# A change to a kernel

A Trainium2 kernel in Tile for eight cores. Each change is traced through the code before it is run; then its result is given, and at the end why.

## The inputs

From the reference program:

~~~python
kernel_name = 'mk_decoder_preln_d1_seqx_r4_095a4c'
~~~

The reference program's inputs, by name, type and shape, before any split over the cores:

~~~text
x: bfloat16 [4, 1024, 256]
ctx_1024: bfloat16 [4, 77, 256]
L0_attn_qkv_w: bfloat16 [768, 256]
L0_attn_qkv_b: bfloat16 [768]
L0_attn_out_w: bfloat16 [256, 256]
L0_attn_out_b: bfloat16 [256]
L0_xattn_Wq: bfloat16 [256, 256]
L0_xattn_bq: bfloat16 [256]
L0_xattn_Wk: bfloat16 [256, 256]
L0_xattn_bk: bfloat16 [256]
L0_xattn_Wv: bfloat16 [256, 256]
L0_xattn_bv: bfloat16 [256]
L0_xattn_Wo: bfloat16 [256, 256]
L0_xattn_bo: bfloat16 [256]
L0_ffn_W_router: bfloat16 [256, 8]
L0_ffn_b_router: bfloat16 [8]
L0_ffn_W1: bfloat16 [8, 256, 1024]
L0_ffn_b1: bfloat16 [8, 1024]
L0_ffn_W2: bfloat16 [8, 1024, 256]
L0_ffn_b2: bfloat16 [8, 256]
~~~

## The kernel

This version passes the check below. Lines that stand in the diff are not repeated here, as marked.

~~~python
import ml_dtypes
import numpy as np
import concourse.bass as bass
from concourse import mybir
from concourse.kernels.custom_comms.mesh import tile_mesh_allgather_device
from contextlib import ExitStack
BF = mybir.dt.bfloat16
F32 = mybir.dt.float32
AF = mybir.ActivationFunctionType
OP = mybir.AluOpType
AX = mybir.AxisListType
D, H, DH = 256, 16, 16
S, SQ, CTX = 1024, 512, 77
NE, FF = 8, 1024
I32 = mybir.dt.int32
PSUM = bass.MemoryType.PSUM
CHUNKS = ((0, 256), (256, 256))
def input_shard_spec():
    return {
        "x": (("core_a", "core_b"), None, None),
        "ctx_1024": (("core_a", "core_b"), None, None),
    }
def _tables():
    il = np.arange(128)
    q = np.zeros((128, SQ))
    kown = np.zeros((128, SQ))
    koth = np.zeros((2, 128, SQ))
    for j in range(4):
        for qb in range(4):
            sl = slice(128 * qb, 128 * qb + 128)
            q[32 * j + 16 + qb, sl] = 1
            q[32 * j + 20 + qb, sl] = 1
            q[32 * j + 24 + qb, sl] = il
            for lb in range(4):
                kl = slice(128 * lb, 128 * lb + 128)
                for tab, dist in ((kown, lb - qb), (koth[0], lb + 4 - qb), (koth[1], lb - 4 - qb)):
                    s = np.sign(dist)
                    tab[32 * j + 16 + qb, kl] = -4 * 128 * abs(dist)
                    tab[32 * j + 20 + qb, kl] = -4 * s * il
                    tab[32 * j + 24 + qb, kl] = 4 * s
        kown[32 * j + 28 : 32 * j + 30] = 1
        koth[:, 32 * j + 28 : 32 * j + 30] = 1
    slope = np.zeros((128, 4))
    for t in range(4):
        for j in range(4):
            slope[32 * j + 16 : 32 * j + 28, t] = 0.5 ** (4 * t + j)
            slope[32 * j + 28 : 32 * j + 32, t] = 1
    dist = np.abs(il[:, None] - il[None, :]).astype(np.float32)
    selb = np.zeros((128, 4))
    for j in range(4):
        selb[32 * j + 16, j] = 1
    return q, kown, koth, slope, dist, selb
def kernel(tc, ins, outs):
    nc = tc.nc
    ins = {k: v[:] for k, v in ins.items()}
    out = outs[0][:].rearrange("b s d -> (b s) d")
    bf = lambda a: np.ascontiguousarray(a).astype(ml_dtypes.bfloat16)
    tq, tko, tkx, tslope, tdist, tselb = _tables()
    c_id = nc.inline_tensor(bf(np.eye(128)), name="c_id")
    c_q = nc.inline_tensor(bf(tq), name="c_q")
    c_ko = nc.inline_tensor(bf(tko), name="c_ko")
    c_kx = nc.inline_tensor(bf(tkx), name="c_kx")
    c_sl = nc.inline_tensor(tslope.astype(np.float32), name="c_sl")
    c_selb = nc.inline_tensor(bf(tselb), name="c_selb")
    def nosync(a, b):
        tc.add_manual_dep(a.ins, b.ins.name, mybir.DependencyInfo(mybir.DependencyClass.NoSync, mybir.DependencyReason.DATA), reason="order")
    def sync(a, b):
        tc.add_manual_dep(a.ins, b.ins.name, mybir.DependencyInfo(mybir.DependencyClass.Sync, mybir.DependencyReason.DATA), reason="order")
    with ExitStack() as es:
        cst = es.enter_context(tc.tile_pool(name="cst", bufs=1))
        wk = es.enter_context(tc.tile_pool(name="wk", bufs=2))
# ... lines 72 to 77 stand in the diff
            return ps2.tile(shape, dt, name=name, tag="sp")
        def pt(shape, dt, name):
            return ps1.tile(shape, dt, name=name, tag="ps1")
        def ac(shape, dt, name):
            return ps1.tile(shape, dt, name=name, tag="acc")
        flip = [0]
        def mix(shape, dt, name):
            flip[0] ^= 1
            return (pt if flip[0] else ac)(shape, dt, name)
        def order(insts):
            for a, b in zip(insts, insts[1:]):
                nosync(b, a)
            return insts[-1]
        xt = C([128, 8, D], BF, "xt")
        wqkv = C([128, 6, D], BF, "wqkv")
        ident = C([128, 128], BF, "ident")
        qtab = C([128, SQ], BF, "qtab")
        ktab = C([128, 2, SQ], BF, "ktab")
        slope = C([128, 4], F32, "slope")
        x = ins["x"]
        half = nc.sync.snap(nc.sync.partition_id() % 2)
        last_sp = order([
            nc.sync.dma_start(xt[:, 0:4, :], x[0, bass.ds(half * 512, 512), :].rearrange("(t p) d -> p t d", p=128)),
            nc.sync.dma_start(xt[:, 4:8, :], x[0, bass.ds((1 - half) * 512, 512), :].rearrange("(t p) d -> p t d", p=128)),
            nc.sync.dma_start(ktab[:, 1, :], c_kx[bass.ds(half, 1)].rearrange("o p s -> p (o s)")),
        ])
        order([
            nc.scalar.dma_start(ident[:], c_id[:]),
            nc.scalar.dma_start(wqkv[:], ins["L0_attn_qkv_w"].rearrange("(i p) d -> p i d", p=128)),
            nc.scalar.dma_start(qtab[:], c_q[:]),
            nc.scalar.dma_start(ktab[:, 0, :], c_ko[:]),
        ])
        rq = C([128, 128], BF, "rq")
        nc.vector.memset(rq[0:32, :], 0.0)
        qb = ins["L0_attn_qkv_b"].rearrange("(t j w e) -> t j w e", t=4, j=4, w=3)
        disti = C([128, 128], I32, "disti")
        dist = C([128, 128], F32, "dist")
        last_pool = order([
            nc.gpsimd.iota(disti[:], [[1, 128]], base=0, channel_multiplier=-1),
            nc.gpsimd.dma_start(rq[0:4, :].rearrange("t (j e) -> t j e", j=4)[:, :, 0:16], qb[:, :, 0, :]),
            nc.gpsimd.dma_start(slope[:], c_sl[:]),
            nc.gpsimd.dma_start(rq[4:8, :].rearrange("t (j e) -> t j e", j=4)[:, :, 0:16], qb[:, :, 2, :]),
        ])
        di = nc.vector.scalar_tensor_tensor(dist[:], disti[:], -1.0, disti[:], OP.mult, OP.max)
        wqT = C([128, 2, H, 32], BF, "wqT")
        wkT = C([128, 2, H, 32], BF, "wkT")
        wvT = C([128, 2, H, DH], BF, "wvT")
        vaug = C([128, 8, H, 32], BF, "vaug")
        nc.gpsimd.memset(wqT[:, :, :, 16:32], 0.0)
        nc.gpsimd.memset(wkT[:, :, :, 16:32], 0.0)
        nc.gpsimd.memset(vaug[:, :, :, 16:32], 1.0)
        mhalf = C([128, 4], F32, "mhalf")
        nc.vector.memset(mhalf[:], -0.5)
        def rsqrt(mv, n, tag):
            y = wk.tile([128, n], F32, name=tag + "y", tag="rs_y")
# ... lines 133 to 139 stand in the diff
                a = nc.vector.bn_stats(st[:, i, :], src(i))
                if after is not None:
                    nosync(a, after)
            for i in range(n):
                nc.vector.bn_aggr(mv[:, i, :], st[:, i, :])
            rs = rsqrt(mv, n, name)
            if "s" in norm:
                nb = wk.tile([128, n], F32, name=name + "_nb", tag="ln_nb")
                nc.vector.scalar_tensor_tensor(nb[:], mv[:, :, 0], -1.0, rs[:], OP.mult, OP.mult)
            xn = wk.tile([128, n, D], BF, name=name + "_xn", tag="ln_xn")
            last = None
            for j, e in enumerate(evac):
                p = ps([128, 2, 256], BF, name + "_T")
                for k in range(2):
                    i = 2 * j + k
                    if norm[i] == "v":
                        last = nc.vector.tensor_scalar(xn[:, i, :], src(i), mv[:, i, 0:1], rs[:, i : i + 1], OP.subtract, OP.mult)
# ... lines 157 to 173 stand in the diff
        ex = C([128, H, 128], BF, "ex")
        def ex_heads(t):
            for h in range(4 * t, 4 * t + 4):
                nc.scalar.activation(ex[:, h, :], dist[:], AF.Exp, scale=-(0.5**h))
        ex_heads(0)
# ... lines 179 to 185 stand in the diff
            nc.scalar.copy(wvT[:, c], pv[:, :, 2, :])
# ... lines 187 to 193 stand in the diff
        kT = C([128, 4, 2, 512], BF, "kT")
        xnT = C([128, 2, S], BF, "xnT")
# ... lines 196 to 221 stand in the diff
        outb1 = C([1, D], BF, "outb1")
        brb = C([128, NE], BF, "brb")
        bo1 = C([1, D], BF, "bo1")
        woutr = C([128, 2, D], BF, "woutr")
        xw = {n: C([128, 2, D], BF, "x" + n) for n in ("Wq", "Wk", "Wv", "Wo")}
        ctxr = C([CTX, D], BF, "ctxr")
        wrt = C([128, 2, NE], BF, "wrt")
        b2t = C([NE, D], BF, "b2t")
        ones1 = C([1, 128], BF, "ones1")
        nc.gpsimd.memset(ones1[:], 1.0)
        w1 = C([128, NE, 2, FF], BF, "w1")
        w2 = C([128, NE, 8, D], BF, "w2")
        cols_in = [(rows[64 + 2 * i : 66 + 2 * i, :], ins["L0_xattn_" + n].rearrange("(c f) -> c f", f=128)) for i, n in enumerate(("bq", "bk", "bv"))]
        order([last_sp] + [nc.sync.dma_start(d, s) for d, s in [
            (woutr[:], ins["L0_attn_out_w"].rearrange("(c p) d -> p c d", p=128)),
            (xw["Wo"][:], ins["L0_xattn_Wo"].rearrange("(c p) d -> p c d", p=128)),
            (ctxr[:], ins["ctx_1024"][0]),
            (xw["Wk"][:], ins["L0_xattn_Wk"].rearrange("(c p) d -> p c d", p=128)),
            (xw["Wq"][:], ins["L0_xattn_Wq"].rearrange("(c p) d -> p c d", p=128)),
            (xw["Wv"][:], ins["L0_xattn_Wv"].rearrange("(c p) d -> p c d", p=128)),
            (bo1[:], ins["L0_xattn_bo"].partition_broadcast(1)),
            (outb1[:], ins["L0_attn_out_b"].partition_broadcast(1)),
            (rows[0:64, :], ins["L0_ffn_b1"].rearrange("e (c f) -> (e c) f", f=128)),
        ] + cols_in])
        def late_loads(after):
            ld = [
                (selb[:], c_selb[:]),
                (brb[:], ins["L0_ffn_b_router"].partition_broadcast(128)),
                (wrt[:], ins["L0_ffn_W_router"].rearrange("(c p) e -> p c e", p=128)),
                (b2t[:], ins["L0_ffn_b2"]),
            ]
            for e in range(NE):
                ld.append((w1[:, e], ins["L0_ffn_W1"][e].rearrange("(c p) f -> p c f", p=128)))
                ld.append((w2[:, e], ins["L0_ffn_W2"][e].rearrange("(c p) d -> p c d", p=128)))
            prev = None
            for d, s in ld:
                a = nc.sync.dma_start(d, s)
                sync(a, after)
                if prev is not None:
                    nosync(a, prev)
                prev = a
        woT = C([128, 4, 2, 128], BF, "woT")
        xWoT = C([128, 2, D], BF, "xWoT")
        gT = C([128, 2, CTX], BF, "gT")
        kbr = C([1, CTX], BF, "kbr")
        vo = C([CTX, D], BF, "vo")
        outr = C([1, D], BF, "outr")
        cols = C([128, 72], F32, "cols")
        colsb = C([128, 72], BF, "colsb")
        b1c = lambda e, f: cols[:, e * 8 + f : e * 8 + f + 1]
        bqc = lambda c: colsb[:, 64 + c : 65 + c]
        bkc = lambda c: colsb[:, 66 + c : 67 + c]
        bvc = lambda c: colsb[:, 68 + c : 69 + c]
        def late_weights(pt, cp):
            wop = C([128, 2, 4, 4, 32], BF, "wop")
            nc.gpsimd.memset(wop[:], 0.0)
            for c in range(2):
                nc.gpsimd.tensor_copy(wop[:, c, :, :, 0:16], woutr[:, c, :].rearrange("p (t j e) -> p t j e", t=4, j=4))
# ... lines 280 to 308 stand in the diff
            nT = C([128, 2, D], BF, "nT")
            uvec = C([128, 2], BF, "uvec")
            wvec = C([128, 2], F32, "wvec")
            for lw, rw, dst in ((xw["Wk"], xw["Wq"], mT), (xw["Wv"], xWoT, nT)):
# ... lines 313 to 439 stand in the diff
        def middle(q0, Q, ps, norm):
            t0, nt = q0 // 128, Q // 128
            rs = res[:, t0 : t0 + nt, :]
            p = ps([128, nt, D], F32, "op")
# ... lines 444 to 451 stand in the diff
            layernorm(lambda i: res[:, t0 + i, :], nt, "ln2", ps, norm, "v", xn2T[:])
            yield
            p = ps([128, nt, CTX], F32, "xs")
# ... lines 455 to 462 stand in the diff
            px = wk.tile([128, nt, CTX], BF, name="px")
            ls = wk.tile([128, nt], F32, name="ls")
            for i in range(nt):
                nc.scalar.activation(px[:, i, :], p[:, i, :], AF.Exp, bias=nm[:, i : i + 1], scale=1.0 / 16, accum_out=ls[:, i : i + 1])
            nc.vector.reciprocal(ls[:], ls[:])
            for i in range(nt):
                nc.vector.tensor_scalar(px[:, i, :], px[:, i, :], ls[:, i : i + 1], None, OP.mult)
# ... lines 470 to 484 stand in the diff
            yield
# ... lines 486 to 492 stand in the diff
            nm = wk.tile([128, nt], F32, name="nm2")
            ee = wk.tile([128, nt, NE], F32, name="ee")
            s2 = wk.tile([128, nt], F32, name="s2")
            wmb = wk.tile([128, nt, NE], BF, name="wmb")
            for i in range(nt):
                nc.vector.max(m8[:, i, :], lg[:, i, :])
            nc.vector.tensor_scalar(nm[:], m8[:, :, 0], -1.0, None, OP.mult)
            for i in range(nt):
                nc.scalar.activation(ee[:, i, :], lg[:, i, :], AF.Exp, bias=nm[:, i : i + 1])
                nc.vector.scalar_tensor_tensor(wm[:, t0 + i, :], lg[:, i, :], m8[:, i, 1:2], ee[:, i, :], OP.is_ge, OP.mult, accum_out=s2[:, i : i + 1])
            nc.vector.reciprocal(s2[:], s2[:])
            for i in range(nt):
                nc.vector.tensor_scalar(wm[:, t0 + i, :], wm[:, t0 + i, :], s2[:, i : i + 1], None, OP.mult)
            nc.vector.tensor_copy(wmb[:], wm[:, t0 : t0 + nt, :])
# ... lines 507 to 519 stand in the diff
            tts = range(q0 // 128, (q0 + Q) // 128)
            g = 512 // Q
            for e in range(NE):
                hT = wk.tile([128, 8, Q], BF, name="hT")
                for f0 in range(0, 8, 2):
# ... lines 525 to 531 stand in the diff
                            nc.scalar.activation(hT[:, f, :], p[:, i, :], AF.Relu, bias=b1c(e, f))
                        else:
                            nc.vector.tensor_scalar(hT[:, f, :], p[:, i, :], b1c(e, f), 0.0, OP.add, OP.max)
                    yield
# ... lines 536 to 542 stand in the diff
        def gather(q0, Q, k):
            nt = Q // 128
            mine = C([128, nt * D], BF, "mine%d" % k)
            every = C([128, 8, nt * D], BF, "every%d" % k)
            nc.vector.tensor_copy(mine[:], res[:, q0 // 128 : q0 // 128 + nt, :].rearrange("p t d -> p (t d)"))
            tile_mesh_allgather_device(tc, every[:], mine[:], "R p f -> S p R f", replica_groups=[list(range(8))])
            o = out.rearrange("(r t p) d -> p r t d", r=8, p=128)
# ... lines 550 to 582 stand in the diff
        pull(ga, 999)
        gather(*CHUNKS[0], 0)
        pull(experts(*CHUNKS[1], big), 999)
        gather(*CHUNKS[1], 1)
~~~

## The check

Each version is built for the chip and then run in the instruction-level simulator with its race detector on. The run must end, and the outputs must be finite and agree with the reference within bounds. A version can fail by a data race, a semaphore race, a deadlock, NaN or inf, wrong values, a read of memory that it has not written, or a refusal by the build. The simulator fills memory that was never written with NaN and refuses most reads of bytes that still belong to an earlier tile. Tile gives a tile its slot at its first write; tiles of one tag take their slots in the order in which the code first writes them, while other ready work may be reordered; a deadlock over slots is found when the kernel is built.

## Change 1, to the kernel above

~~~diff
--- before.py
+++ after.py
@@ -72,6 +72,20 @@
         pp = es.enter_context(tc.tile_pool(name="pp", bufs=8))
         ps2 = es.enter_context(tc.tile_pool(name="ps2", bufs=3, space=PSUM))
         ps1 = es.enter_context(tc.tile_pool(name="ps1", bufs=1, space=PSUM))
+        class Te:
+            chain = False
+            last = None
+            def _do(self, f, a, k):
+                i = f(*a, **k)
+                if self.chain and self.last is not None:
+                    nosync(i, self.last)
+                self.last = i if self.chain else None
+                return i
+            def matmul(self, *a, **k):
+                return self._do(nc.tensor.matmul, a, k)
+            def transpose(self, *a, **k):
+                return self._do(nc.tensor.transpose, a, k)
+        te = Te()
         def C(shape, dt, name):
             return cst.tile(shape, dt, name=name)
         def big(shape, dt, name):
@@ -133,7 +147,7 @@
             nc.vector.tensor_scalar(y[:], mv[:, :, 1], 1e-5, None, OP.add)
             nc.gpsimd.tensor_tensor(y[:], y[:], mhalf[:, 0:n], OP.pow)
             return y
-        def layernorm(src, n, name, ps, norm, evac, dstT, after=None, first=None):
+        def layernorm_steps(src, n, name, ps, norm, evac, dstT, after=None, first=None):
             st = wk.tile([128, n, 6], F32, name=name + "_st", tag="ln_st")
             mv = wk.tile([128, n, 2], F32, name=name + "_mv", tag="ln_mv")
             for i in range(n):
@@ -157,17 +171,21 @@
                     else:
                         nc.scalar.activation(xn[:, i, :], src(i), AF.Identity, bias=nb[:, i : i + 1], scale=rs[:, i : i + 1])
                     for c in range(2):
-                        t = nc.tensor.transpose(p[:, c, 128 * k : 128 * k + 128], xn[:, i, 128 * c : 128 * c + 128], ident[:])
+                        t = te.transpose(p[:, c, 128 * k : 128 * k + 128], xn[:, i, 128 * c : 128 * c + 128], ident[:])
                         if first is not None:
                             nosync(t, first)
                 (nc.vector.tensor_copy if e == "v" else nc.scalar.copy)(dstT[:, :, 256 * j : 256 * j + 256], p[:])
-            return xn, last
+                yield last
+        def layernorm(*a, **k):
+            for last in layernorm_steps(*a, **k):
+                pass
+            return last
         warm = C([128, 512], BF, "warm")
         nc.vector.memset(warm[:], 1.0)
         def warm_up(n, after=None):
             wps = ac([128, 512], F32, "wps")
             for _ in range(n):
-                m = nc.tensor.matmul(wps[:], warm[:, 0:128], warm[:], start=True, stop=True)
+                m = te.matmul(wps[:], warm[:, 0:128], warm[:], start=True, stop=True)
                 if after is not None:
                     nosync(m, after)
         warm_up(6)
@@ -179,7 +197,7 @@
         for c in range(2):
             p = big([128, 6 * 128], BF, "wT")
             for i in range(6):
-                nc.tensor.transpose(p[:, 128 * i : 128 * i + 128], wqkv[:, i, 128 * c : 128 * c + 128], ident[:])
+                te.transpose(p[:, 128 * i : 128 * i + 128], wqkv[:, i, 128 * c : 128 * c + 128], ident[:])
             pv = p[:].rearrange("p (h w e) -> p h w e", h=H, w=3)
             nc.scalar.copy(wqT[:, c, :, 0:16], pv[:, :, 0, :])
             nc.scalar.copy(wkT[:, c, :, 0:16], pv[:, :, 1, :])
@@ -187,7 +205,7 @@
         qcol = C([128, 4], F32, "qcol")
         vcolb = C([128, 4], BF, "vcolb")
         p = pt([128, 32], BF, "rqT")
-        rqt = nc.tensor.transpose(p[:], rq[0:32, :], ident[0:32, 0:32])
+        rqt = te.transpose(p[:], rq[0:32, :], ident[0:32, 0:32])
         nc.scalar.copy(qcol[:], p[:, 0:4])
         nc.scalar.copy(vcolb[:], p[:, 4:8])
         qT = C([128, 4, SQ], BF, "qT")
@@ -196,26 +214,19 @@
         def prep_q(t, lo=0, n=512, ps=None):
             p = (ps or pt)([128, n], F32, "qp")
             for c in range(2):
-                nc.tensor.matmul(p[:], wqT[:, c, 4 * t : 4 * t + 4, :].rearrange("p h e -> p (h e)"), xnT[:, c, lo : lo + n], start=c == 0, stop=c == 1)
+                te.matmul(p[:], wqT[:, c, 4 * t : 4 * t + 4, :].rearrange("p h e -> p (h e)"), xnT[:, c, lo : lo + n], start=c == 0, stop=c == 1)
             nc.vector.scalar_tensor_tensor(qT[:, t, lo : lo + n], p[:], qcol[:, t : t + 1], qtab[:, lo : lo + n], OP.add, OP.add)
         def prep_k(t, hf, lo=0, n=512, ps=None):
             p = (ps or pt)([128, n], F32, "kp")
             for c in range(2):
-                nc.tensor.matmul(p[:], wkT[:, c, 4 * t : 4 * t + 4, :].rearrange("p h e -> p (h e)"), xnT[:, c, 512 * hf + lo : 512 * hf + lo + n], start=c == 0, stop=c == 1)
+                te.matmul(p[:], wkT[:, c, 4 * t : 4 * t + 4, :].rearrange("p h e -> p (h e)"), xnT[:, c, 512 * hf + lo : 512 * hf + lo + n], start=c == 0, stop=c == 1)
             nc.vector.scalar_tensor_tensor(kT[:, t, hf, lo : lo + n], ktab[:, hf, lo : lo + n], slope[:, t : t + 1], p[:], OP.mult, OP.add)
         def prep_v(kb, ps=None, cp=None):
             p = (ps or pt)([128, 2, 256], F32, "vp")
             for i in range(2):
                 for c in range(2):
-                    nc.tensor.matmul(p[:, i, :], xnT[:, c, 128 * (kb + i) : 128 * (kb + i) + 128], wvT[:, c].rearrange("p h e -> p (h e)"), start=c == 0, stop=c == 1)
+                    te.matmul(p[:, i, :], xnT[:, c, 128 * (kb + i) : 128 * (kb + i) + 128], wvT[:, c].rearrange("p h e -> p (h e)"), start=c == 0, stop=c == 1)
             (cp or nc.vector.tensor_copy)(vaug[:, kb : kb + 2, :, 0:16], p[:].rearrange("p i (h e) -> p i h e", h=H))
-        def prep_vv(kb):
-            p = big([128, 4, 256], F32, "vp2")
-            for i in range(4):
-                for c in range(2):
-                    nc.tensor.matmul(p[:, i, :], xnT[:, c, 128 * (kb + i) : 128 * (kb + i) + 128], wvT[:, c].rearrange("p h e -> p (h e)"), start=c == 0, stop=c == 1)
-            for h, cp in ((0, nc.vector.tensor_copy), (2, nc.scalar.copy if kb == 0 else nc.vector.tensor_copy)):
-                cp(vaug[:, kb + h : kb + h + 2, :, 0:16], p[:, h : h + 2, :].rearrange("p i (h e) -> p i h e", h=H))
         rows = C([128, 128], BF, "rows")
         nc.vector.memset(rows[:], 0.0)
         selb = C([128, 4], BF, "selb")
@@ -280,29 +291,29 @@
             p = pt([128, 4, 256], BF, "wT2")
             for t in range(4):
                 for i in range(2):
-                    nc.tensor.transpose(p[:, t, 128 * i : 128 * i + 128], wop[:, i, t].rearrange("p j e -> p (j e)"), ident[:])
+                    te.transpose(p[:, t, 128 * i : 128 * i + 128], wop[:, i, t].rearrange("p j e -> p (j e)"), ident[:])
             cp(woT[:].rearrange("p t c o -> p t (c o)"), p[:])
             yield
             p = pt([1, D], F32, "obp")
             for t in range(4):
-                nc.tensor.matmul(p[:], vcolb[:, t : t + 1], woT[:, t].rearrange("p c o -> p (c o)"), start=t == 0, stop=t == 3)
+                te.matmul(p[:], vcolb[:, t : t + 1], woT[:, t].rearrange("p c o -> p (c o)"), start=t == 0, stop=t == 3)
             nc.vector.tensor_tensor(outr[:], p[:], outb1[:], OP.add)
             yield
             p = pt([128, 128], BF, "rowsT")
-            nc.tensor.transpose(p[:], rows[:], ident[:])
+            te.transpose(p[:], rows[:], ident[:])
             cp(cols[:], p[:, 0:72])
             cp(colsb[:], p[:, 0:72])
             yield
             p = pt([128, 2, 256], BF, "wT2")
             for c in range(2):
                 for i in range(2):
-                    nc.tensor.transpose(p[:, c, 128 * i : 128 * i + 128], xw["Wo"][:, i, 128 * c : 128 * c + 128], ident[:])
+                    te.transpose(p[:, c, 128 * i : 128 * i + 128], xw["Wo"][:, i, 128 * c : 128 * c + 128], ident[:])
             cp(xWoT[:], p[:])
             yield
             ctxT = C([128, 2, CTX], BF, "ctxT")
             p = pt([128, 2, CTX + 1], BF, "ctxp")
             for c in range(2):
-                nc.tensor.transpose(p[:, c, 0:CTX], ctxr[:, 128 * c : 128 * c + 128], ident[0:CTX, 0:CTX])
+                te.transpose(p[:, c, 0:CTX], ctxr[:, 128 * c : 128 * c + 128], ident[0:CTX, 0:CTX])
             cp(ctxT[:], p[:, :, 0:CTX])
             yield
             mT = C([128, 2, D], BF, "mT")
@@ -313,127 +324,138 @@
                 p = pt([128, 2, D], F32, "mp")
                 for a in range(2):
                     for c in range(2):
-                        nc.tensor.matmul(p[:, a, :], lw[:, c, 128 * a : 128 * a + 128], rw[:, c, :], start=c == 0, stop=c == 1)
+                        te.matmul(p[:, a, :], lw[:, c, 128 * a : 128 * a + 128], rw[:, c, :], start=c == 0, stop=c == 1)
                 cp(dst[:], p[:])
                 yield
             p = pt([128, 4], F32, "up")
             for a in range(2):
                 for c in range(2):
-                    nc.tensor.matmul(p[:, a : a + 1], xw["Wk"][:, c, 128 * a : 128 * a + 128], bqc(c), start=c == 0, stop=c == 1)
+                    te.matmul(p[:, a : a + 1], xw["Wk"][:, c, 128 * a : 128 * a + 128], bqc(c), start=c == 0, stop=c == 1)
             for a in range(2):
                 for c in range(2):
-                    nc.tensor.matmul(p[:, 2 + a : 3 + a], xw["Wq"][:, c, 128 * a : 128 * a + 128], bkc(c), start=c == 0, stop=c == 1)
+                    te.matmul(p[:, 2 + a : 3 + a], xw["Wq"][:, c, 128 * a : 128 * a + 128], bkc(c), start=c == 0, stop=c == 1)
             cp(uvec[:], p[:, 0:2])
             cp(wvec[:], p[:, 2:4])
             yield
             p = pt([128, 2, CTX], F32, "gp")
             for a in range(2):
                 for c in range(2):
-                    nc.tensor.matmul(p[:, a, :], mT[:, c, 128 * a : 128 * a + 128], ctxT[:, c, :], start=c == 0, stop=c == 1)
+                    te.matmul(p[:, a, :], mT[:, c, 128 * a : 128 * a + 128], ctxT[:, c, :], start=c == 0, stop=c == 1)
             for a in range(2):
                 nc.vector.tensor_scalar(gT[:, a, :], p[:, a, :], wvec[:, a : a + 1], None, OP.add)
             yield
             p = pt([1, CTX], F32, "kbp")
             for c in range(2):
-                nc.tensor.matmul(p[:], uvec[:, c : c + 1], ctxT[:, c, :], start=c == 0, stop=c == 1)
+                te.matmul(p[:], uvec[:, c : c + 1], ctxT[:, c, :], start=c == 0, stop=c == 1)
             cp(kbr[:], p[:])
             yield
             c2 = C([1, D], BF, "c2")
             p = pt([1, D], F32, "c2p")
             for c in range(2):
-                nc.tensor.matmul(p[:], bvc(c), xWoT[:, c, :], start=c == 0, stop=c == 1)
+                te.matmul(p[:], bvc(c), xWoT[:, c, :], start=c == 0, stop=c == 1)
             nc.vector.tensor_tensor(c2[:], p[:], bo1[:], OP.add)
             yield
             p = pt([CTX, D], F32, "vop")
             for c in range(2):
-                nc.tensor.matmul(p[:], ctxT[:, c, :], nT[:, c, :], start=c == 0, stop=False)
-            nc.tensor.matmul(p[:], ones1[:, 0:CTX], c2[:], start=False, stop=True)
+                te.matmul(p[:], ctxT[:, c, :], nT[:, c, :], start=c == 0, stop=False)
+            te.matmul(p[:], ones1[:, 0:CTX], c2[:], start=False, stop=True)
             cp(vo[:], p[:])
             yield
         warm_up(7, rqt)
-        _, ln_a = layernorm(lambda i: xt[:, i, :], 4, "ln1a", mix, "vvvv", "vs", xnT[:, :, 0:512], after=di, first=rqt)
+        ln_a = layernorm(lambda i: xt[:, i, :], 4, "ln1a", mix, "vvvv", "vs", xnT[:, :, 0:512], after=di, first=rqt)
         prep_q(0, ps=pt)
         prep_k(0, 0, ps=ac)
         def ln_other():
-            layernorm(lambda i: xt[:, 4 + i, :], 4, "ln1b", pt, "svsv", "sv", xnT[:, :, 512:1024], after=ln_a)
+            return layernorm_steps(lambda i: xt[:, 4 + i, :], 4, "ln1b", pt, "vvvv", "vv", xnT[:, :, 512:1024], after=ln_a)
         attT = C([128, 4, SQ], BF, "attT")
-        chain = [None]
-        def pe_block(insts):
-            if chain[0] is not None:
-                nosync(insts[0], chain[0])
-            chain[0] = insts[-1]
-        def attention(q0, Q, hooks):
-            nk = 512 // Q
-            nb = 8 // nk
-            batches = [(t, b) for t in range(4) for b in range(nb)]
-            live = {}
-            accs = {}
-            def scores(n):
-                t, b = batches[n]
-                sps = [big([128, 2, nk, Q], F32, "sp") for _ in range(2)]
-                mm = []
-                for kk in range(nk):
-                    kb = b * nk + kk
-                    for j in range(4):
-                        r = 32 * j
-                        mm.append(nc.tensor.matmul(sps[j // 2][:, j % 2, kk, :], kT[r : r + 32, t, kb // 4, 128 * (kb % 4) : 128 * (kb % 4) + 128], qT[r : r + 32, t, q0 : q0 + Q], start=True, stop=True, skip_group_check=True))
-                pe_block(mm)
-                live[n] = sps
-            def exps(n):
-                t, b = batches[n]
-                out = []
-                for pr, sp in enumerate(live[n]):
-                    pe = pp.tile([128, 2, nk, Q], BF, name="pe")
-                    a = nc.scalar.activation(pe[:], sp[:], AF.Exp, scale=0.25)
-                    for kk in range(nk):
-                        kb = b * nk + kk
-                        o = 128 * kb - q0
-                        if 0 <= o < Q:
-                            h0 = 4 * t + 2 * pr
-                            nc.gpsimd.tensor_tensor(pe[:, :, kk, o : o + 128], pe[:, :, kk, o : o + 128], ex[:, h0 : h0 + 2, :], OP.mult)
-                    out.append(pe)
-                live[n] = out
-                return a
-            def pv(n):
-                t, b = batches[n]
-                if b == 0:
-                    accs[t] = ps1.tile([128, Q], F32, name="acc", tag="acc")
-                acc = accs[t]
-                pes = live.pop(n)
-                mm = []
-                for kk in range(nk):
-                    kb = b * nk + kk
-                    for j in range(4):
-                        mm.append(nc.tensor.matmul(acc[32 * j : 32 * j + 32, :], vaug[:, kb, 4 * t + j, :], pes[j // 2][:, j % 2, kk, :], start=kb == 0, stop=kb == 7, skip_group_check=True))
-                pe_block(mm)
-                if b == nb - 1:
-                    finish(t)
-            def finish(t):
-                acc = accs.pop(t)
-                oraw = wk.tile([128, Q], BF, name="oraw")
-                nc.vector.tensor_copy(oraw[:], acc[:])
-                nq = Q // 128
-                p = pt([128, Q + 4 * nq], F32, "lb")
-                for i in range(nq):
-                    nc.tensor.matmul(p[:, Q + 4 * i : Q + 4 * i + 4], oraw[:, 128 * i : 128 * i + 128], selb[:], start=True, stop=True)
-                rl = wk.tile([128, nq, 4], F32, name="rl")
-                nc.vector.tensor_scalar(rl[:].rearrange("p n j -> p (n j)"), p[:, Q : Q + 4 * nq], 1e-30, 0.0, OP.subtract, OP.max)
-                rlb = wk.tile([128, nq, 4, 32], BF, name="rlb")
-                nc.vector.reciprocal(rl[:], rl[:])
-                nc.vector.tensor_copy(rlb[:], rl[:].unsqueeze(3).to_broadcast([128, nq, 4, 32]))
-                for i in range(nq):
-                    nc.tensor.matmul(p[:, 128 * i : 128 * i + 128], rlb[:, i].rearrange("p j e -> p (j e)"), ident[:], start=True, stop=True)
-                nc.vector.tensor_tensor(attT[:, t, q0 : q0 + Q], oraw[:], p[:, 0:Q], OP.mult)
+        N = 32
+        batches = [(ch, t, b) for ch in range(2) for t in range(4) for b in range(4)]
+        live = {}
+        accs = {}
+        oraws = {}
+        def scores(n):
+            ch, t, b = batches[n]
+            q0 = 256 * ch
+            sps = [big([128, 2, 2, 256], F32, "sp") for _ in range(2)]
+            for kk in range(2):
+                kb = 2 * b + kk
+                for j in range(4):
+                    r = 32 * j
+                    te.matmul(sps[j // 2][:, j % 2, kk, :], kT[r : r + 32, t, kb // 4, 128 * (kb % 4) : 128 * (kb % 4) + 128], qT[r : r + 32, t, q0 : q0 + 256], start=True, stop=True, skip_group_check=True)
+            live[n] = sps
+        def exps(n):
+            ch, t, b = batches[n]
+            out = []
+            for pr, sp in enumerate(live[n]):
+                pe = pp.tile([128, 2, 2, 256], BF, name="pe")
+                a = nc.scalar.activation(pe[:], sp[:], AF.Exp, scale=0.25)
+                for kk in range(2):
+                    o = 128 * (2 * b + kk) - 256 * ch
+                    if 0 <= o < 256:
+                        h0 = 4 * t + 2 * pr
+                        (nc.gpsimd, nc.vector)[pr].tensor_tensor(pe[:, :, kk, o : o + 128], pe[:, :, kk, o : o + 128], ex[:, h0 : h0 + 2, :], OP.mult)
+                out.append(pe)
+            live[n] = out
+            return a
+        def pv(n):
+            ch, t, b = batches[n]
+            if b == 0:
+                accs[0] = ps1.tile([128, 2, 256], F32, name="acc", tag="acc")
+            acc = accs[0]
+            pes = live.pop(n)
+            for kk in range(2):
+                kb = 2 * b + kk
+                for j in range(4):
+                    te.matmul(acc[32 * j : 32 * j + 32, 0, :], vaug[:, kb, 4 * t + j, :], pes[j // 2][:, j % 2, kk, :], start=kb == 0, stop=kb == 7, skip_group_check=True)
+            if b == 3:
+                oraw = wk.tile([128, 256], BF, name="oraw")
+                nc.vector.tensor_copy(oraw[:], acc[:, 0, :])
+                oraws[4 * ch + t] = oraw
+        def dummy(n):
+            for _ in range(n):
+                te.matmul(accs[0][:, 1, :], warm[:, 0:128], warm[:, 0:256], start=True, stop=True, skip_group_check=True)
+        def norm_a(g):
+            p = pt([128, 8], F32, "lp")
+            for i in range(2):
+                te.matmul(p[:, 4 * i : 4 * i + 4], oraws[g][:, 128 * i : 128 * i + 128], selb[:], start=True, stop=True)
+            rl = wk.tile([128, 8], F32, name="rl")
+            nc.vector.tensor_scalar(rl[:], p[:], 1e-30, 0.0, OP.subtract, OP.max)
+            nc.vector.reciprocal(rl[:], rl[:])
+            rlb = wk.tile([128, 2, 4, 32], BF, name="rlb")
+            nc.vector.tensor_copy(rlb[:], rl[:].rearrange("p (n j) -> p n j", n=2).unsqueeze(3).to_broadcast([128, 2, 4, 32]))
+            oraws[g] = (oraws[g], rlb)
+        def norm_b(g):
+            oraw, rlb = oraws.pop(g)
+            p = pt([128, 256], F32, "rb")
+            for i in range(2):
+                te.matmul(p[:, 128 * i : 128 * i + 128], rlb[:, i].rearrange("p j e -> p (j e)"), ident[:], start=True, stop=True)
+            ch, t = divmod(g, 4)
+            nc.vector.tensor_tensor(attT[:, t, 256 * ch : 256 * ch + 256], oraw[:], p[:], OP.mult)
+        def attention(first, main, dum):
+            te.chain = True
             scores(0)
-            for n in range(len(batches)):
-                if n + 1 < len(batches):
+            for n in range(N + 2):
+                if n < N:
+                    a = exps(n)
+                    if n == 0:
+                        late_loads(a)
+                if n >= 6 and n % 4 == 2:
+                    norm_a(n // 4 - 1 if n < N + 2 else 7)
+                if n >= 7 and n % 4 == 3:
+                    norm_b(n // 4 - 1)
+                for f in first.get(n, ()):
+                    f()
+                if n >= 2:
+                    pv(n - 2)
+                for f in main.get(n, ()):
+                    f()
+                if n + 1 < N:
+                    if n >= 2:
+                        dummy(dum(n))
                     scores(n + 1)
-                a = exps(n)
-                if n >= 1:
-                    pv(n - 1)
-                for f in hooks.get(n, ()):
-                    f(a)
-            pv(len(batches) - 1)
+            te.chain = False
+            norm_a(7)
+            norm_b(7)
         res = C([128, 4, D], F32, "res")
         wm = C([128, 4, NE], F32, "wm")
         xn3T = C([128, 2, SQ], BF, "xn3T")
@@ -444,8 +466,8 @@
             for i in range(nt):
                 tsl = slice(q0 + 128 * i, q0 + 128 * i + 128)
                 for t in range(4):
-                    nc.tensor.matmul(p[:, i, :], attT[:, t, tsl], woT[:, t].rearrange("p c o -> p (c o)"), start=t == 0, stop=False)
-                nc.tensor.matmul(p[:, i, :], ones1[:], outr[:], start=False, stop=True)
+                    te.matmul(p[:, i, :], attT[:, t, tsl], woT[:, t].rearrange("p c o -> p (c o)"), start=t == 0, stop=False)
+                te.matmul(p[:, i, :], ones1[:], outr[:], start=False, stop=True)
                 nc.vector.tensor_tensor(res[:, t0 + i, :], p[:, i, :], xt[:, t0 + i, :], OP.add)
             yield
             xn2T = wk.tile([128, 2, Q], BF, name="xn2T")
@@ -455,8 +477,8 @@
             for i in range(nt):
                 tsl = slice(128 * i, 128 * i + 128)
                 for c in range(2):
-                    nc.tensor.matmul(p[:, i, :], xn2T[:, c, tsl], gT[:, c, :], start=c == 0, stop=False)
-                nc.tensor.matmul(p[:, i, :], ones1[:, 0:128], kbr[:], start=False, stop=True)
+                    te.matmul(p[:, i, :], xn2T[:, c, tsl], gT[:, c, :], start=c == 0, stop=False)
+                te.matmul(p[:, i, :], ones1[:, 0:128], kbr[:], start=False, stop=True)
             nm = wk.tile([128, nt], F32, name="nm")
             nc.vector.tensor_reduce(nm[:], p[:], AX.X, OP.max)
             nc.vector.tensor_scalar(nm[:], nm[:], -1.0 / 16, None, OP.mult)
@@ -470,15 +492,15 @@
             yield
             p = ps([CTX, nt, 128], BF, "pxT")
             for i in range(nt):
-                nc.tensor.transpose(p[:, i, :], px[:, i, :], ident[:])
+                te.transpose(p[:, i, :], px[:, i, :], ident[:])
             pxT = wk.tile([CTX, nt, 128], BF, name="pxTs")
             nc.vector.tensor_copy(pxT[:], p[:])
             yield
             p = ps([128, nt, D], F32, "xo")
             for i in range(nt):
                 for c in range(2):
-                    nc.tensor.matmul(p[:, i, :], xn2T[:, c, 128 * i : 128 * i + 128], xWoT[:, c, :], start=c == 0, stop=False)
-                nc.tensor.matmul(p[:, i, :], pxT[:, i, :], vo[:], start=False, stop=True)
+                    te.matmul(p[:, i, :], xn2T[:, c, 128 * i : 128 * i + 128], xWoT[:, c, :], start=c == 0, stop=False)
+                te.matmul(p[:, i, :], pxT[:, i, :], vo[:], start=False, stop=True)
                 nc.vector.tensor_tensor(res[:, t0 + i, :], p[:, i, :], res[:, t0 + i, :], OP.add)
             yield
             layernorm(lambda i: res[:, t0 + i, :], nt, "ln3", ps, norm, "v", xn3T[:, :, q0 : q0 + Q])
@@ -486,7 +508,7 @@
             p = ps([128, nt, NE], F32, "lg")
             for i in range(nt):
                 for c in range(2):
-                    nc.tensor.matmul(p[:, i, :], xn3T[:, c, q0 + 128 * i : q0 + 128 * i + 128], wrt[:, c, :], start=c == 0, stop=c == 1)
+                    te.matmul(p[:, i, :], xn3T[:, c, q0 + 128 * i : q0 + 128 * i + 128], wrt[:, c, :], start=c == 0, stop=c == 1)
             lg = wk.tile([128, nt, NE], F32, name="lgs")
             nc.vector.tensor_tensor(lg[:], p[:], brb[:].unsqueeze(1).to_broadcast([128, nt, NE]), OP.add)
             m8 = wk.tile([128, nt, 8], F32, name="m8")
@@ -507,13 +529,13 @@
             yield
             p = ps([NE, nt, 128], BF, "wmp")
             for i in range(nt):
-                nc.tensor.transpose(p[:, i, :], wmb[:, i, :], ident[:])
+                te.transpose(p[:, i, :], wmb[:, i, :], ident[:])
             wmT = wk.tile([NE, nt, 128], BF, name="wmT")
             nc.vector.tensor_copy(wmT[:], p[:])
             yield
             p = ps([128, nt, D], F32, "b2p")
             for i in range(nt):
-                nc.tensor.matmul(p[:, i, :], wmT[:, i, :], b2t[:], start=True, stop=True)
+                te.matmul(p[:, i, :], wmT[:, i, :], b2t[:], start=True, stop=True)
             nc.vector.tensor_tensor(rs, p[:], rs, OP.add)
             yield
         def experts(q0, Q, ps):
@@ -525,7 +547,7 @@
                     p = ps([128, 2, Q], F32, "hp")
                     for i in range(2):
                         for c in range(2):
-                            nc.tensor.matmul(p[:, i, :], w1[:, e, c, 128 * (f0 + i) : 128 * (f0 + i) + 128], xn3T[:, c, q0 : q0 + Q], start=c == 0, stop=c == 1)
+                            te.matmul(p[:, i, :], w1[:, e, c, 128 * (f0 + i) : 128 * (f0 + i) + 128], xn3T[:, c, q0 : q0 + Q], start=c == 0, stop=c == 1)
                     for i in range(2):
                         f = f0 + i
                         if i and ps is not pt:
@@ -536,7 +558,7 @@
                 p = ps([128, 2, D], F32, "yp")
                 for i, tt in enumerate(tts):
                     for f in range(8):
-                        nc.tensor.matmul(p[:, i, :], hT[:, f, 128 * i : 128 * i + 128], w2[:, e, f, :], start=f == 0, stop=f == 7)
+                        te.matmul(p[:, i, :], hT[:, f, 128 * i : 128 * i + 128], w2[:, e, f, :], start=f == 0, stop=f == 7)
                 for i, tt in enumerate(tts):
                     nc.vector.scalar_tensor_tensor(res[:, tt, :], p[:, i, :], wm[:, tt, e : e + 1], res[:, tt, :], OP.mult, OP.add)
                 yield
@@ -550,33 +572,43 @@
             for r in range(8):
                 eng = (nc.sync, nc.scalar)[r % 2]
                 eng.dma_start(o[:, r, q0 // 128 : q0 // 128 + nt, :], every[:, r, :].rearrange("p (t d) -> p t d", t=nt))
-        lw = late_weights(pt, nc.vector.tensor_copy)
-        hooks = {
-            0: [lambda a: late_loads(a), lambda a: prep_vv(0), lambda a: ln_other(), lambda a: prep_k(0, 1)],
-            1: [lambda a: prep_q(1, ps=pt), lambda a: prep_vv(4)],
-            2: [lambda a: prep_k(1, 0)],
-            3: [lambda a: prep_k(1, 1), lambda a: ex_heads(1)],
-            4: [lambda a: prep_q(2)],
-            5: [lambda a: prep_k(2, 0)],
-            6: [lambda a: prep_k(2, 1)],
-            7: [lambda a: prep_q(3), lambda a: ex_heads(2)],
-            8: [lambda a: prep_k(3, 0)],
-            9: [lambda a: prep_k(3, 1), lambda a: ex_heads(3)],
-        }
-        for n in range(10, 16):
-            hooks[n] = [lambda a: pull(lw, 2)]
         def pull(g, n):
             for _ in range(n):
                 if next(g, "end") == "end":
                     return False
             return True
+        lw = late_weights(pt, nc.vector.tensor_copy)
         def chain_a():
             yield from middle(*CHUNKS[0], pt, "vv")
             yield from experts(*CHUNKS[0], pt)
         ga = chain_a()
-        attention(*CHUNKS[0], hooks)
-        pull(lw, 99)
-        attention(*CHUNKS[1], {n: [lambda a: pull(ga, 1 if n < 8 else 2)] for n in range(0, 16)})
+        lno = ln_other()
+        first = {
+            0: [lambda: prep_v(0, ac, nc.scalar.copy)],
+            1: [lambda: prep_v(2, ac)],
+            2: [lambda: prep_q(1)],
+            3: [lambda: prep_v(4)],
+        }
+        main = {
+            0: [lambda: pull(lno, 1)],
+            1: [lambda: pull(lno, 1), lambda: prep_k(0, 1)],
+            2: [lambda: prep_k(1, 0)],
+            3: [lambda: prep_v(6)],
+            4: [lambda: prep_k(1, 1), lambda: ex_heads(1)],
+            5: [lambda: prep_q(2)],
+            6: [lambda: prep_k(2, 0)],
+            7: [lambda: prep_k(2, 1)],
+            8: [lambda: prep_q(3), lambda: ex_heads(2)],
+            9: [lambda: prep_k(3, 0)],
+            10: [lambda: prep_k(3, 1), lambda: ex_heads(3)],
+        }
+        for n in range(11, 18):
+            main[n] = [lambda: pull(lw, 2)]
+        main[18] = [lambda: pull(lw, 99)]
+        for n in range(20, 32):
+            first[n] = [lambda: pull(ga, 1)]
+            main[n] = [lambda: pull(ga, 1)]
+        attention(first, main, lambda n: 2)
         gb = middle(*CHUNKS[1], big, "vs")
         while pull(gb, 1):
             pull(ga, 3)
~~~

### Trace

1. The hunks in order.
- `Te`: wraps `matmul` and `transpose`; with `chain` on, each PE instruction gets a NoSync edge to the previous one.
- `layernorm_steps`: a generator that yields `last` per evacuation. `layernorm` drains it and returns `last` only. `warm_up` uses `te`.
- Weight transposes, `rqT`, `prep_q`, `prep_k`, `prep_v`: only `te` replaces the engine call. `prep_vv` is removed.
- `late_weights`: `te` only, on tag `ps1`.
- `ln_other`: returns a generator, all on VectorE.
- Attention: one loop of 32 batches over both chunks. `pv` lags by two, `acc` becomes `[128, 2, 256]` F32, `dummy` writes `acc[:, 1, :]`, and `norm_a`/`norm_b` replace `finish`. The mask product alternates between `nc.gpsimd` and `nc.vector`.
- `middle` and `experts`: `te` only.
- Schedule: `first` and `main` dicts replace `hooks`. They place `prep_*`, `ex_heads`, `lw` and `ga`.

2. PSUM space. `sp` tiles are 2·2·256·4 = 4096 bytes, 2 banks each, and three slots give 6 banks. `ps1` holds one bank for tag `ps1` and one for `acc`. The new acc is 2·256·4 = 2048 bytes, exactly one bank. The total is 8 banks, so space closes.

3. Can the PE chain and the slots wait on each other? At trip n, `exps(n)` is coded before `scores(n + 1)`, so the two `sp` tiles of batch n have their readers ahead of the next pair. With three slots, the first tile of `scores(n + 1)` takes the free slot and the second waits for an exp of batch n. That exp needs only PE work earlier in the chain. For `pe`, batches n, n-1 and n-2 hold 6 of 8 slots before `pv(n - 2)` releases two. For tag `acc`, `prep_v(0, ac, ...)` and `prep_v(2, ac)` come at n = 0 and 1, and the first attention acc at n = 2. Each is evacuated before the next allocation. No cycle appears.

4. `oraw` and normalisation indices. Group g ends with `pv(4g + 3)` at n = 4g + 5. `norm_a` runs at n = 6, 10, ..., 30 for g = 0..6, and `norm_b` at n = 7, ..., 31. The loop ends at n = 33, where `pv(31)` makes `oraws[7]`, and the two calls after the loop take g = 7. With `bufs=2`, group g + 1's `oraw` at 4g + 9 follows group g's last reader at 4g + 7. Indices close.

5. Layernorm values. `ln_a` receives `last`, a VectorE instruction, and `nosync(a, after)` accepts it. With `"vvvv"` the branch `if norm[i] == "v"` always sets `last`, and `nb` is unused. The generator is pulled at `main[0]` and `main[1]`, which writes `xnT` columns 512:768 and then 768:1024. `prep_k(0, 1)` follows the second pull. This closes.

6. Do V, Q and K arrive in time? `pv(0)` at n = 2 needs `vaug` 0,1, made in `first[0]`. `pv(1)` at n = 3 needs blocks 2,3, made in `first[1]`. `pv(2)` at n = 4 needs 4,5, made in `first[3]`. `pv(3)` at n = 5 needs 6,7, made in `main[3]`. `scores(2)`, issued late in n = 1, reads `kT[:, 0, 1]`, just written by `prep_k(0, 1)`. `scores(4)`, late in n = 3, has `prep_q(1)` from `first[2]` and `prep_k(1, 0)` from `main[2]`. `scores(6)` in n = 5 has `prep_k(1, 1)` from `main[4]`. `scores(8)` in n = 7 has `prep_q(2)` and `prep_k(2, 0)`. `scores(12)` in n = 11 has `prep_q(3)` and `prep_k(3, 0)`. All are written earlier in the code.

7. Does `ex` arrive in time? `ex_heads(0)` fills heads 0..3 before the loop. `batches[4]` is `(0, 1, 0)`: ch = 0, t = 1, b = 0. In `exps(4)`, `o = 128 * (2 * b + kk) - 256 * ch` gives 0 and 128, both inside `0 <= o < 256`. So `h0 = 4 * t + 2 * pr` is 4 and 6, and the product reads `ex[:, 4:6, :]` and `ex[:, 6:8, :]`.
The only writer of heads 4..7 is `ex_heads(1)`, placed in `4: [lambda: prep_k(1, 1), lambda: ex_heads(1)]` of `main`. Trip 4 calls `a = exps(n)` first and walks `main.get(n, ())` later. The read is traced before its writer.

8. Could the scheduler still put the writer first? Dependencies follow traced accesses. Here the read comes first, so `ex_heads(1)` must wait for it as a write after a read. The bytes of heads 4..7 in `ex` are therefore never written when `exps(4)` multiplies by them. The old code had `ex_heads(1)` in hook 3, ahead of `exps(4)`. The new position is one trip late.

9. The same test for the others. `exps(8)`, batch (0, 2, 0), reads heads 8..11, while `ex_heads(2)` stands in `main[8]`: the same fault. `exps(12)` reads heads 12..15, and `ex_heads(3)` in `main[10]` precedes it. In chunk 1 all heads exist.

10. `dummy`: does `start=True` on `accs[0][:, 1, :]` touch the open group in `acc[:, 0, :]`? Both halves lie in one 2 KiB bank, and the dummy output spans 128 partitions, hence all four quadrants. The Trainium skill's PSUM page states that a `first_mm` matmul clears the written-bits of the whole bank on each quadrant it writes. `pv(0)` at n = 2 opens the group with `start=kb == 0`; two dummies follow. `pv(1)` at n = 3 issues kb = 2 with `start=False`, finds clear bits and overwrites the sum of kb 0,1. Dummies at n = 3 and n = 4 do the same before `pv(2)` and `pv(3)`. Only kb 6,7 survive, for numerator and denominator alike: wrong attention. `skip_group_check=True` on these matmuls asks for no group check. This is a second certain fault.

11. Remaining places. `selb` is loaded by `late_loads(a)` at n = 0 and read from n = 6. `lw` is drained at `main[18]`, before `middle` starts at `first[20]`, and `norm_b(3)` at n = 19 has filled chunk 0 of `attT`. The VectorE product has SBUF operands `pe` and `ex`, both starting at partition 0, which is legal. The dummy reads `warm`, set by memset.

12. Weighing. The uninitialised read of `ex` heads 4..7 at trip 4 holds on every schedule. It is met during the run, when those bytes still carry the simulator's NaN fill. The accumulation loss from `dummy` is equally certain but shows only later. The expected first failure is the read of never-written memory; its NaN could also be the reported symptom.

Verdict before the run: it reads memory that it has not written, or goes out of bounds (chance of passing: 2 in 100).

### Result

The version read memory that it had not written, or went out of bounds.

~~~text
concourse.bass_interp.WorkerFailure: Worker process crashed during simulation: 1 (exit code 1), 2 (exit code 1), 3 (exit code 1), 4 (exit code 1), 5 (exit code 1), 6 (exit code 1), 7 (exit code 1), 8 (exit code 1)
Worker 1 raised RuntimeError: Attempt to read data for sbuf tensor ex_151 (id: 21) accessed memory that's uninitialized
(The other workers' errors are in this exception's `raised`, and on stderr.)
~~~

## Trying a fix

Steps 7 to 9 found it: `ex_151` is the tile `ex`, whose heads 4..7 `exps(4)` reads before `ex_heads(1)`; `exps(8)` and `ex_heads(2)` repeat the slip. Each writer must move one trip earlier. Step 10's `dummy` must stop clearing the written-bits of the open group.

~~~diff
--- before.py
+++ after.py
@@ -414,5 +414,5 @@
         def dummy(n):
             for _ in range(n):
-                te.matmul(accs[0][:, 1, :], warm[:, 0:128], warm[:, 0:256], start=True, stop=True, skip_group_check=True)
+                te.matmul(accs[0][:, 1, :], warm[:, 0:128], warm[:, 0:256], start=False, stop=True, skip_group_check=True)
         def norm_a(g):
             p = pt([128, 8], F32, "lp")
@@ -594,10 +594,10 @@
             1: [lambda: pull(lno, 1), lambda: prep_k(0, 1)],
             2: [lambda: prep_k(1, 0)],
-            3: [lambda: prep_v(6)],
-            4: [lambda: prep_k(1, 1), lambda: ex_heads(1)],
+            3: [lambda: prep_v(6), lambda: ex_heads(1)],
+            4: [lambda: prep_k(1, 1)],
             5: [lambda: prep_q(2)],
             6: [lambda: prep_k(2, 0)],
-            7: [lambda: prep_k(2, 1)],
-            8: [lambda: prep_q(3), lambda: ex_heads(2)],
+            7: [lambda: prep_k(2, 1), lambda: ex_heads(2)],
+            8: [lambda: prep_q(3)],
             9: [lambda: prep_k(3, 0)],
             10: [lambda: prep_k(3, 1), lambda: ex_heads(3)],
~~~

Heads 4..7 and 8..11 are now written in trips 3 and 7, before their reads. Each group's first `pv` clears all four quadrants, so the first dummy overwrites columns 256..511 and later ones add finite values nobody reads; the sums in columns 0..255 keep their bits. No tile or slot is added. The risk is a check that dislikes `start=False` on those columns, or a fault not yet reached; both weigh little. Chance of passing: 85 in 100.

The patched version passed the check.

The run confirms the two patches together; neither was run alone, so the loss through `dummy` is argued, not shown, and the patched version was not run on a chip. The patch cures the fault. It keeps the batch loop, the PE chain and every dummy, giving up only the later places of two `ex_heads` calls in the schedule. The printed lines show no other place to mend.

## Why change 1 failed

Dependencies follow code order: a write traced after a read waits for that read and cannot supply its data. In the earlier passing kernel, hooks 3 and 7 called `ex_heads(1)` and `ex_heads(2)` one trip before use.

The order of the read and the write comes from the code. The message confirms that bytes of `ex` were read that had not been written; it does not say which heads. A chip would be harmed: the diagonal blocks of chunk 0 for heads 4..11 would be multiplied by whatever those SBUF bytes hold.

The trace in hindsight. The forecast was right. Step 7 decided it, and step 8 ruled out reordering.

Step 10 is false in one count: "Only kb 6,7 survive" does not hold for the last group. `dummy` needs `n + 1 < N`, so none runs at n = 31 or later. That group loses only kb 0,1 to the dummies of n = 30 and keeps kb 2 to 7. For groups 0 to 6 the count is right. Step 1 is too wide where it puts `ln_other` "all on VectorE": the normalising and the evacuations are there, but the transposes run on TensorE and the power in `rsqrt` on `nc.gpsimd`. The forecast does not rest on it.

The second fault itself follows from the Trainium skill's PSUM page, but no run showed it: the failing run stopped earlier. The patched version lacks it, since its dummies use `start=False` and clear no bits. The message settles step 12's doubt: the read was refused, and no NaN was reported.

To carry over. When lazily filled table slices are rescheduled in a software-pipelined loop, compare each slice's first reading trip with its writing trip, including the order of calls inside one trip. When filler matmuls share a PSUM bank and one of its quadrants with an open group, check their start flag.
